# A change to a kernel

A Trainium2 kernel in raw Bass. Each change is traced through the code before it is run; then its result is given, and at the end why.

## The inputs

From the reference program:

~~~python
kernel_name = 'mk_decoder_preln_d1_seqx_r8_1c11e7'
~~~

The reference program's inputs, by name, type and shape:

~~~text
x: float32 [16, 256, 128]
ctx_1024: float32 [16, 1601, 128]
L0_attn_Wqkv: float32 [8, 24]
L0_attn_bqkv: float32 [24]
L0_attn_Wr: float32 [128, 128]
L0_attn_br: float32 [128]
L0_xattn_W: float32 [128, 128]
L0_xattn_b: float32 [128]
L0_ffn_gate_w: float32 [8, 128]
L0_ffn_gate_bias: float32 [8]
L0_ffn_w1: float32 [8, 256, 128]
L0_ffn_w2: float32 [8, 128, 256]
L0_ffn_w3: float32 [8, 256, 128]
L0_ffn_sw1: float32 [256, 128]
L0_ffn_sw2: float32 [128, 256]
L0_ffn_sw3: float32 [256, 128]
~~~

## The kernel

This version passes the check below. Parts that the changes do not touch are left out, as marked.

~~~python
from contextlib import ExitStack
import struct
import numpy as np
import concourse.bass as bass
from concourse import mybir
ALU = mybir.AluOpType
ACT = mybir.ActivationFunctionType
AX = mybir.AxisListType
F32 = mybir.dt.float32
F32R = mybir.dt.float32r
BF16 = mybir.dt.bfloat16
I32 = mybir.dt.int32
P = 128
B, S, D = 16, 256, 128
T = S // P
NT = B * T
H = 16
HE = D // H
HA = 2
HG = H // HA
# ... lines 21 to 36 left out
WS = NE * 2 * INTER // B
EPS = 1e-5
SCALE = float(1.0 / np.sqrt(np.float32(HE)))
NEG = -1.0e30
TOPK = 2
WIDE = 3
ROW = D + 2
REGION = B * S + 3 * P
PAIRS = (B * S * TOPK // P + E) // 2
SLOTS = 2 * PAIRS
SPARE = SLOTS - B * S * TOPK // P
SORTED = E * REGION + SPARE * P
DUMP = TOPK * B * S
# ... lines 50 to 57 stand in the diff
    with ExitStack() as stack:
        def sb(name, shape, dt=F32):
            return stack.enter_context(nc.sbuf_tensor(name, shape, dt))
        def sem(name):
            return stack.enter_context(nc.semaphore(name))
        ps = stack.enter_context(nc.psum_tensor("banks", [P, 8, 512], F32))
        dq = nc.dram_tensor("q_parts", [HA, 3, P // HA, S], BF16).ap()
        dk = nc.dram_tensor("k_stack", [HA, 6, P // HA, S], BF16).ap()
        dsort = nc.dram_tensor("sorted_rows", [SORTED, ROW], F32).ap()
        dy = nc.dram_tensor("routed_out", [DUMP, D], F32).ap()
        cst = sb("cst", [P, C_END])
        ident_bf = sb("ident_bf", [P, P], BF16)
        mask_bf = sb("mask_bf", [P, NG, P], BF16)
# ... lines 71 to 78 left out
        ident = cst[:, C_ID:C_ID + P]
        upper = cst[:, C_U:C_U + P]
        ones = cst[:, C_ONE:C_ONE + P]
        xall = sb("xall", [P, NT, D])
        st = sb("st", [P, T, 6])
        mv = sb("mv", [P, T, 2])
        rstd = sb("rstd", [P, 3, T])
        xn1, xn2 = sb("xn1", [P, T, D]), sb("xn2", [P, T, D])
        xb = sb("xb", [P, T, D])
        xn1T, xn2T = sb("xn1T", [P, S]), sb("xn2T", [P, S])
        st2 = sb("st2", [P, T, 6])
        mv2 = sb("mv2", [P, T, 2])
        rstd2 = sb("rstd2", [P, 3, T])
# ... lines 92 to 99 stand in the diff
        em = sb("em", [P, T, H])
        emc = [sb(f"emc{n}", [P, T, H]) for n in range(2)]
        mT = sb("mT", [3 * H, S], BF16)
        m_r = sb("m_r", [P, T, H])
        mq = sb("mq", [P, T, HA, 3, HG], BF16)
        sv = sb("sv", [P, T, D])
        emsv = [sb(f"emsv{n}", [P, T, D]) for n in range(2)]
        prob = [sb(f"prob{n}", [P, 3 * 512]) for n in range(2)]
        oT = sb("oT", [P, NG, S])
        den = sb("den", [P, T, H])
        rden = sb("rden", [P, T, H])
        num = sb("num", [P, T, D])
        on = sb("on", [P, T, D])
        onT = sb("onT", [P, S])
        q2 = sb("q2", [P, S])
        q2_hi, q2_lo = sb("q2_hi", [P, S], F32R), sb("q2_lo", [P, S], F32R)
        infoT = sb("infoT", [P, M])
        info_hi, info_lo = sb("info_hi", [P, MF3], F32R), sb("info_lo", [P, MF3], F32R)
        info_tail = sb("info_tail", [P, TAIL])
        info = sb("info", [P, NB, D])
        xprob = [sb(f"xprob{n}", [P, 7 * P]) for n in range(2)]
        xprobT = [sb(f"xprobT{n}", [P, 7, P]) for n in range(2)]
        xmax, xsum, xc, xcs, xw, xdiff = (sb(n, [P, 2 * T]) for n in ("xmax", "xsum", "xc", "xcs", "xw", "xdiff"))
        xmin, xden, xrec = (sb(n, [P, T]) for n in ("xmin", "xden", "xrec"))
        s = {n: sem(n) for n in (
# ... lines 125 to 131 stand in the diff
            "o_ps", "den_done", "rden_done", "num_done", "on_done", "onT_ps", "onT_sb", "wr_ps", "x2_done",
            "ln2_stats", "ln2_aggr", "ln2_eps", "ln2_rstd", "xn2_done", "xn2T_ps", "xn2T_sb", "q2_ps", "q2_sb", "q2_lo_done",
            "infoT_in", "info_hi_done", "info_lo_done",
            "xs_ps", "xmax_done", "xexp_done", "xt_ps", "xpv_ps", "xrec_done", "x3_done",
            "minus_half_done", "w2_in", "w13_hi_done", "w13_lo_done", "xt_sb", "xmin_done", "xdiff_done", "xc_done", "xw_step", "xden_done", "xw_done", "out_done")}
        def after(eng, name, count):
            if count > 0:
# ... lines 139 to 146 stand in the diff
        st3, mv3, rstd3 = sb("st3", [P, T, 6]), sb("mv3", [P, T, 2]), sb("rstd3", [P, 3, T])
        xn3 = sb("xn3", [P, T, D])
        tri_bf, ones_bf = sb("tri_bf", [P, P], BF16), sb("ones_bf", [P, P], BF16)
        logit, ex, biased = (sb(n, [P, T, E]) for n in ("logit", "ex", "biased"))
        above = sb("above", [P, T, E, E])
        order = sb("order", [P, T, E])
        lmax, esum, erec = (sb(n, [P, T]) for n in ("lmax", "esum", "erec"))
        wsum = sb("wsum", [P, T, TOPK])
        oh = sb("oh", [P, T, TOPK, E])
        oh_bf = sb("oh_bf", [P, T, E], BF16)
        ohw, ohr = sb("ohw", [P, T, TOPK, E]), sb("ohr", [P, T, TOPK, E])
        rank = sb("rank", [P, T, E])
        filled = sb("filled", [P, E])
# ... lines 160 to 165 left out
        past = parts[0:1].rearrange("p c z t -> p (c z t)").bitcast(F32)[:, 0:SLOTS * E].rearrange("p (n e) -> p n e", e=E)
        past_n = kst[0][0:1].rearrange("p g t -> p (g t)").bitcast(F32)[:, 0:SLOTS * E].rearrange("p (n e) -> p n e", e=E)
# ... lines 168 to 170 left out
        x3_hi, x3_lo = ([qst[n][:].rearrange("p g t -> p (g t)").bitcast(F32R)[:, z * GN:(z + 1) * GN] for n in range(2)] for z in range(2))
        sil = [prob[z][:, 2 * GN:3 * GN] for z in range(2)]
        h = [[prob[n][:, z * GN:(z + 1) * GN] for z in range(2)] for n in range(2)]
        sorted_in = [infoT[:, n * GT * ROW:(n + 1) * GT * ROW].rearrange("p (t r) -> p t r", r=ROW) for n in range(3)]
        sorted_in += [info[:].rearrange("p m d -> p (m d)")[:, n * GT * ROW:(n + 1) * GT * ROW].rearrange("p (t r) -> p t r", r=ROW)
                      for n in range(3)]
        xT_hi = [info_hi[:, n * GN:(n + 1) * GN] for n in range(2)]
        xT_lo = [info_lo[:, n * GN:(n + 1) * GN] for n in range(2)]
        gated = [xprob[n][:, 0:GN].rearrange("p (t i) -> p t i", t=2) for n in range(2)]
        hid = [xprobT[n][:].rearrange("p m n -> p (m n)")[:, 0:GN].rearrange("p (t i) -> p t i", t=2) for n in range(2)]
        hidT = [oT[:].rearrange("p n t -> p (n t)")[:, n * GN:(n + 1) * GN] for n in range(2)]
        routed = [vaug[0][:].rearrange("p t h e -> p (t h e)")[:, n * D:(n + 1) * D] for n in range(8)]
        back = [t[:, 0:E, :].rearrange("p e n -> p (e n)").bitcast(F32).rearrange("p (t d) -> p t d", d=D) for t in (w13_hi, w13_lo)]
        UP_BANKS, X_BANK, H_BANK = (0, 2), 5, 6
# ... lines 185 to 191 stand in the diff
            s[n] = sem(n)
        for n in range(NGR):
            s[f"home{n}"] = sem(f"home{n}_out")
            s[f"back{n}"] = sem(f"back{n}_in")
        def moe_pe(pe):
            def shared_up(g, z):
                if z == 0:
                    pe.wait_ge(s["x3_lo_done"], g + 1)
                if g == EARLY:
                    pe.wait_ge(s["shid_done"], PAIRS)
                else:
                    pe.wait_ge(s["h_done"], 2 * g - 1 + z)
                for half_w in range(2):
                    w = slice(half_w * INTER + z * P, half_w * INTER + (z + 1) * P)
                    for n, (a, b) in enumerate(((w13_hi, x3_hi), (w13_lo, x3_hi), (w13_hi, x3_lo))):
# ... lines 207 to 218 left out
            def early_up(g, z):
# ... lines 220 to 226 left out
                for half_w in range(2):
                    w = slice(half_w * INTER + z * P, half_w * INTER + (z + 1) * P)
                    for n, (a, b) in enumerate(((w13_hi, x3_hi), (w13_lo, x3_hi), (w13_hi, x3_lo))):
# ... lines 230 to 261 left out
            def sorted_up(q):
# ... lines 263 to 267 left out
                for t in range(2):
                    of = bass.ds(expert[2 * q + t], 1)
                    c = slice((2 * (q % 2) + t) * P, (2 * (q % 2) + t + 1) * P)
                    for n, (a, b) in enumerate(((xT_hi, w13_hi), (xT_lo, w13_hi), (xT_hi, w13_lo))):
# ... lines 272 to 292 left out
            def rest():
# ... lines 294 to 299 left out
                pe.wait_ge(s["filled_set"], B + 1)
                pe.wait_ge(s["x3_done"], 4 * B)
                pe.wait_ge(s["slots_done"], 1)
# ... lines 303 to 320 left out
        def moe_act(act):
            def shared_hi(g):
                if g < 2:
                    act.wait_ge(s["gamma_ps"], 12 * B)
# ... lines 325 to 381 left out
        def moe_dve(dve):
# ... lines 383 to 399 left out
            def final(n, ins):
                ins.then_inc(s["final"], 1)
                dve.wait_ge(s["final"], n)
            def slots():
                base, at = cst[0:1, C_REG:C_REG + E], cst[0:1, C_AT:C_AT + SLOTS]
                number = cst[0:1, C_SLOT:C_SLOT + SLOTS].unsqueeze(2).to_broadcast([1, SLOTS, E])
                dve.wait_ge(s["filled_set"], B + 1)
                dve.wait_ge(s["p_exp"], 12 * B)
                final(1, dve.scalar_tensor_tensor(tiles_i[:], filled[0:1, :], float(P - 1), base, ALU.add, ALU.subtract))
                final(2, dve.tensor_scalar(tiles_i[:], tiles_i[:], 7, None, ALU.logical_shift_right))
                final(3, dve.tensor_copy(tiles_f[:], tiles_i[:]))
                final(4, dve.tensor_tensor_scan(tiles_end[:], cst[0:1, C_ONE:C_ONE + E], tiles_f[:], 0.0, ALU.mult, ALU.add))
                final(5, dve.tensor_tensor(past, number, tiles_end[:].unsqueeze(1).to_broadcast([1, SLOTS, E]), ALU.is_ge))
                final(6, dve.tensor_tensor(past_n, past, tiles_f[:].unsqueeze(1).to_broadcast([1, SLOTS, E]), ALU.mult))
                final(7, dve.tensor_reduce(slot_e[:], past, AX.X, ALU.add))
                final(8, dve.tensor_reduce(slot_b[:], past_n, AX.X, ALU.add))
                dve.tensor_copy(expert_i[:], slot_e[:]).then_inc(s["slots_done"], 1)
                final(9, dve.scalar_tensor_tensor(slot_at[:], slot_e[:], float(REGION), at, ALU.mult, ALU.add))
                dve.scalar_tensor_tensor(from_i[:], slot_b[:], float(-P), slot_at[:], ALU.mult, ALU.add).then_inc(s["slots_done"], 1)
            def sorted_lo(g):
# ... lines 420 to 422 left out
                dve.tensor_tensor(xT_lo[g % 2], ps[:, X_BANK, :], xT_hi[g % 2].bitcast(F32), ALU.subtract).then_inc(s["sx_lo"], 1)
# ... lines 424 to 447 left out
        def moe_pool(pool):
# ... lines 449 to 454 left out
            def shared_lo(g):
# ... lines 456 to 458 left out
                pool.tensor_tensor(x3_lo[g % 2], x3T[:, g * GN:(g + 1) * GN], x3_hi[g % 2].bitcast(F32), ALU.subtract).then_inc(s["x3_lo_done"], 1)
# ... lines 460 to 465 left out
        block = stack.enter_context(nc.Block())
        STEPS = range(3, B)
        KINDS = (2, 0, 1)
        V_BANK, XT_BANK, MISC, A_BANK, G_BANK, O_BANK = 2, 3, 4, 5, 6, 7
        UNITS = [(t, hf) for t in range(T) for hf in range(2)]
        def bank_of(b, u):
            if u % 2 and b < WIDE:
                return G_BANK if b == 0 else 0
            return A_BANK
        def gamma_bank_of(b, u):
            if u % 2 and b < WIDE - 1:
# ... lines 477 to 479 left out
        def _(sp):
# ... lines 481 to 485 left out
            def later_inputs(i):
# ... lines 487 to 492 left out
                elif i == 3:
                    sp.wait_ge(s["pad_done"], 2)
                    sp.dma_start(dsort[E * REGION:SORTED, :].rearrange("(n p) r -> p n r", p=P),
                                 pad[:].unsqueeze(1).to_broadcast([P, SPARE, ROW])).then_inc(s["spare_out"], 16)
# ... lines 497 to 507 left out
            def load_info(b, hf):
                if live(b):
                    after(sp, "xpv_ps", 4 * b - 1 + hf)
                    if hf == 0:
                        sp.dma_start(info[:, 0:7, :], ctx_rows(b)[:, 0:7, :]).then_inc(s["info0_in"], 16)
                    else:
                        sp.dma_start(info[:, 7:MB, :], ctx_rows(b)[:, 7:MB, :]).then_inc(s["info1_in"], 16)
                        sp.dma_start(info[0:MR, MB, :], ctx[b, MF:M, :]).then_inc(s["info1_in"], 16)
            def blank_tails(l):
                if l == B - 2:
                    sp.wait_ge(s["pad_at_done"], 1)
                    sp.wait_ge(s["pad_done"], 2)
                    for e in range(E):
                        at = sp.value_load(pad_at[0:1, e:e + 1], min_val=0, max_val=E * REGION - 3 * P)
                        sp.dma_start(dsort[bass.ds(at, 3 * P), :].rearrange("(n p) r -> p n r", p=P),
                                     pad[:].unsqueeze(1).to_broadcast([P, 3, ROW])).then_inc(s["blank_out"], 16)
# ... lines 524 to 566 stand in the diff
                load_w13(0)
                later_inputs(-1)
# ... lines 569 to 596 stand in the diff
                load_infoT(B - 1)
                load_info(B - 2, 1)
                load_info(B - 1, 0)
                load_info(B - 1, 1)
                blank_tails(B - 2)
            begin()
            for i in STEPS:
                step(i)
            finish()
            def rows_at(g):
                return [sp.value_load(from_i[0:1, n:n + 1], min_val=0, max_val=SORTED - P) for n in range(GT * g, GT * g + GT)]
            sp.wait_ge(s["slots_done"], 2)
            first = rows_at(0)
            sp.wait_ge(s["spare_out"], 16)
            sp.wait_ge(s["blank_out"], 16 * E)
# ... lines 612 to 632 left out
                sp.dma_start(out_tiles[:, GT * g:GT * g + GT, :], xall[:, GT * g:GT * g + GT, :]).then_inc(s["out_done"], 16)
            sp.wait_ge(s["out_done"], 16 * NGR)
        @block.tensor
        def _(pe):
            pe.wait_ge(s["consts_in"], 16)
            pe.wait_ge(s["const_done"], 2)
            def keep_awake(n):
                for _ in range(n):
                    pe.matmul(ps[:, XT_BANK, :], lhsT=ident_bf[:], rhs=mask_bf[:].rearrange("p a b -> p (a b)"), start=True, stop=True)
            keep_awake(7)
            pe.wait_ge(s["weights_in"], 16 * 6)
            early_up, early_down, moe_rest = moe_pe(pe)
            def scores(b, u):
# ... lines 646 to 679 stand in the diff
                                   start=False, stop=True, skip_group_check=True))
                    m.then_inc(s["alpha_ps"], 1)
            def maxima_T(b):
                if not live(b):
                    return
                pe.wait_ge(s["msplit_step"], 4 * b + 4)
                if live(b - 4):
                    pe.wait_ge(s["rank_read"], 3 * (b - 4) + 1)
                    pe.wait_ge(s["filled_set"], b - 4 + 2)
                elif live(b - 2):
                    pe.wait_ge(s["q2_sb"], 2 * (b - 2) + 2)
                else:
                    pe.wait_ge(s["qk_sb"], 2 * (b + 1) + 2)
                for t in range(T):
                    mm = pe.matmul(ps[0:3 * H, MISC, t * P:(t + 1) * P], lhsT=mq[:, t].rearrange("p a c g -> p (a c g)"), rhs=ident_bf[:],
# ... lines 695 to 711 left out
            def out_T(b, t):
                if not live(b):
                    return
                if t == 0:
                    pe.wait_ge(s["oT_sb"], 2 * b + 2)
                    pe.wait_ge(s["mT_sb"], min(b + 2, B))
                    if live(b - 3):
                        pe.wait_ge(s["rank_read"], 3 * (b - 3) + 1)
                        pe.wait_ge(s["filled_set"], b - 3 + 2)
# ... lines 721 to 738 left out
            def value_sums(b):
# ... lines 740 to 742 left out
                v0, v1 = vaug[b % 2][:, 0, :, 0:HE], vaug[b % 2][:, 1, :, 0:HE]
                pe.matmul(ps[:, MISC, S:S + P], lhsT=upper, rhs=v0, start=True, stop=False)
                pe.matmul(ps[:, MISC, S:S + P], lhsT=ones, rhs=v1, start=False, stop=True)
                pe.matmul(ps[:, MISC, S + P:2 * S], lhsT=upper, rhs=v1, start=True, stop=True).then_inc(s["sv_ps"], 1)
            def norms_T(i):
# ... lines 748 to 755 left out
                elif live(l):
                    pe.wait_ge(s["q2_sb"], 2 * B)
                    pe.wait_ge(s["rank_read"], 3 * (l - 1) + 1)
                    pe.wait_ge(s["filled_set"], l - 1 + 2)
# ... lines 760 to 824 left out
            def cross_query(j):
                if not live(j):
                    return
                pe.wait_ge(s["xn2T_sb"], j + 1)
                pe.matmul(ps[:, MISC, 0:S], lhsT=wx_sb[:], rhs=xn2T[:], start=True, stop=True).then_inc(s["q2_ps"], 1)
            def ranks(i):
                j, l = i - 2, i - 4
                if not live(l):
                    return
                if live(j):
                    pe.wait_ge(s["q2_sb"], 2 * j + 2)
                else:
# ... lines 837 to 843 stand in the diff
                          rhs=oh_bf[:, 0, :].unsqueeze(1).to_broadcast([P, 2, E]), start=False, stop=False, skip_group_check=True)
                pe.matmul(ps[:, MISC, 2 * E:3 * E], lhsT=ones_bf[:], rhs=oh_bf[:, 1, :],
                          start=False, stop=True, skip_group_check=True).then_inc(s["rank_ps"], 1)
            def cross_scores(k, u):
                if not live(k):
                    return
                t, hf = UNITS[u]
                if u == 0:
                    pe.wait_ge(s["q2_lo_done"], k + 1)
                    if k == 0:
                        pe.wait_ge(s["alpha_max"], 12 * WIDE)
                        pe.wait_ge(s["p_exp"], 12 * (WIDE - 1))
# ... lines 856 to 860 left out
                q = slice(t * P, (t + 1) * P)
                pieces = ((0, 512), (512, H0)) if hf == 0 else ((H0, H0 + 512),)
                for c, (m0, m1) in enumerate(pieces):
                    for n, (a, b) in enumerate(((q2_hi, info_hi), (q2_hi, info_lo), (q2_lo, info_hi))):
# ... lines 865 to 883 left out
            def cross_values(k, u):
# ... lines 885 to 887 left out
                if u == 0:
                    after(pe, "x3_done", 4 * k)
                    pe.wait_ge(s["info0_in"], 16 * k + 16)
                if u == 1:
                    pe.wait_ge(s["info1_in"], 32 * k + 32)
                blocks, parts_of = halves(u)
                for z, part in enumerate(parts_of):
# ... lines 895 to 1126 left out
        def _(act):
# ... lines 1128 to 1182 left out
            def query_key(b):
                if live(b):
                    act.wait_ge(s["qk_ps"], b + 1)
                    after(act, "split_sub", 2 * b)
# ... lines 1187 to 1189 left out
            def split_cast(b, c):
                if not live(b):
                    return
                if c == 0:
                    after(act, "parts0_out", 64 * b)
                    after(act, "parts1_out", 64 * b)
                    act.wait_ge(s["qk_sb"], 2 * b + 2)
                else:
                    act.wait_ge(s["split_sub"], 2 * b + 1)
                act.copy(parts[:, c], (qk, qk_r)[c][:]).then_inc(s["split_cast"], 1)
            def write_second_parts():
                act.wait_ge(s["split_sub"], 2)
                act.dma_start(dq[1].rearrange("c p t -> p c t"), parts[64:P, :, 0, :]).then_inc(s["parts1_out"], 16)
                for c, (s0, s1) in enumerate(((0, 3), (3, 5), (5, 6))):
                    act.dma_start(dk[1, s0:s1].rearrange("c p t -> p c t"),
# ... lines 1205 to 1217 stand in the diff
                    act.wait_ge(s["w13_in"], 16 * b + 16)
                    w = w13_hi[:].rearrange("p e n -> p (e n)")
                    act.copy(w[:, b * WS:(b + 1) * WS], w13_raw[:]).then_inc(s["w13_hi_done"], 1)
            def on_T(j):
                if live(j):
                    act.wait_ge(s["onT_ps"], j + 1)
                    act.copy(onT[:], ps[:, MISC, 0:S]).then_inc(s["onT_sb"], 1)
            def xn2_T(j):
                if live(j):
                    act.wait_ge(s["xn2T_ps"], j + 1)
                    act.copy(xn2T[:], ps[:, MISC, 0:S]).then_inc(s["xn2T_sb"], 1)
            def cross_query(j):
# ... lines 1230 to 1250 left out
            def maxima_T(b):
                if live(b):
# ... lines 1253 to 1255 left out
                    act.copy(mT[:], ps[0:3 * H, MISC, 0:S]).then_inc(s["mT_sb"], 1)
# ... lines 1257 to 1271 left out
            def p_exp(b, v):
                if not live(b):
                    return
                n, kind = v // 3, KINDS[v % 3]
                act.wait_ge(s["gamma_ps"], 12 * b + v + 1)
                if v % 3 == 0 and n >= 2:
                    act.wait_ge(s["pv_ps"], NG * b + n - 1)
                act.activation(prob[n % 2][:, kind * 512:(kind + 1) * 512], ps[:, gamma_bank_of(b, v), :], ACT.Exp, scale=SCALE).then_inc(s["p_exp"], 1)
            def step(i):
# ... lines 1281 to 1287 left out
                split_cast(f, 0)
# ... lines 1289 to 1293 left out
                split_cast(f, 1)
# ... lines 1295 to 1324 left out
            def begin():
# ... lines 1326 to 1330 left out
                split_cast(0, 0)
                split_cast(0, 1)
# ... lines 1333 to 1341 left out
                split_cast(1, 0)
                split_cast(1, 1)
# ... lines 1344 to 1352 left out
                split_cast(2, 0)
# ... lines 1354 to 1356 left out
                split_cast(2, 1)
# ... lines 1358 to 1376 left out
                split_cast(3, 0)
                normalised2(0)
                p_exp(1, 6)
                split_cast(3, 1)
# ... lines 1381 to 1477 left out
                silu(2, 0)
                gate_logits(B - 1)
                gate_exp(B - 1)
                silu(2, 1)
                shared_hi(4)
                silu(3, 0)
                silu(3, 1)
                shared_hi(5)
            begin()
            for i in STEPS:
                step(i)
            finish()
# ... lines 1490 to 1500 stand in the diff
                if live(b):
                    after(dve, aggr, 2 * b)
                    for t in range(T):
                        dve.bn_stats(stt[:, t, :], xall[:, 2 * b + t, :]).then_inc(s[stats], 1)
                    dve.wait_ge(s[stats], 2 * b + 2)
                    after(dve, eps, 2 * b)
                    for t in range(T):
                        dve.bn_aggr(mvt[:, t, :], stt[:, t, :]).then_inc(s[aggr], 1)
            def statistics1(b):
                if b == 0:
                    dve.wait_ge(s["x_first_in"], 16)
                if b == 2 or b == 4:
# ... lines 1513 to 1522 left out
            def first_rest(c):
                dve.wait_ge(s["split_cast"], c + 1)
                if c == 0:
                    dve.tensor_tensor(qk_r[:], qk[:], parts[:, 0], ALU.subtract).then_inc(s["split_sub"], 1)
                else:
                    dve.tensor_tensor(parts[:, 2], qk_r[:], parts[:, 1], ALU.subtract).then_inc(s["split_sub"], 1)
            def alpha_max(b, u):
                if not live(b):
                    return
                n, kind = u // 3, u % 3
                dve.wait_ge(s["alpha_ps"], 12 * b + u + 1)
                bank = ps[:, bank_of(b, u), :]
                if kind == 0:
                    dve.tensor_reduce(mx[:, 0, 4 * n:4 * n + 4, 0], bank.rearrange("p (c n) -> p c n", c=4), AX.X, ALU.max
                                      ).then_inc(s["alpha_max"], 1)
                else:
                    h = 4 * n + 2 * (kind - 1)
                    dve.tensor_reduce(mx[:, 1, h:h + 2, 0], bank.rearrange("p (c n) -> p c n", c=2), AX.X, ALU.max).then_inc(s["alpha_max"], 1)
            def negative_maxima(b):
# ... lines 1542 to 1545 left out
                dve.tensor_reduce(negm[:], mx[:], AX.X, ALU.max, negate=True).then_inc(s["negm_done"], 1)
                m, r = (v[:].rearrange("p t (a g) -> p t a g", g=HG) for v in (negm, m_r))
                dve.wait_ge(s["negm_done"], b + 1)
                after(dve, "mT_ps", b)
                dve.tensor_reduce(mq[:, :, :, 0, :], m.unsqueeze(4), AX.X, ALU.max).then_inc(s["msplit_step"], 1)
                dve.wait_ge(s["msplit_step"], 4 * b + 1)
                dve.tensor_tensor(r, m, mq[:, :, :, 0, :], ALU.subtract).then_inc(s["msplit_step"], 1)
                dve.wait_ge(s["msplit_step"], 4 * b + 2)
                dve.tensor_reduce(mq[:, :, :, 1, :], r.unsqueeze(4), AX.X, ALU.max).then_inc(s["msplit_step"], 1)
                dve.wait_ge(s["msplit_step"], 4 * b + 3)
                dve.tensor_tensor(mq[:, :, :, 2, :], r, mq[:, :, :, 1, :], ALU.subtract).then_inc(s["msplit_step"], 1)
            def value_heads(b):
# ... lines 1558 to 1564 stand in the diff
            def cross_max(k, u):
                if live(k):
                    dve.wait_ge(s["xs_ps"], 4 * k + u + 1)
                    dve.tensor_reduce(xmax[:, u:u + 1], flat(0, HW[UNITS[u][1]]), AX.X, ALU.max, negate=True).then_inc(s["xmax_done"], 1)
            def cross_min(k):
                if live(k):
                    dve.wait_ge(s["xmax_done"], 4 * k + 4)
                    n2 = xmax[:].rearrange("p (t f) -> p t f", f=2)
                    dve.tensor_reduce(xmin[:], n2, AX.X, ALU.min).then_inc(s["xmin_done"], 1)
            def cross_rec(k):
                if live(k):
                    dve.wait_ge(s["xden_done"], k + 1)
# ... lines 1577 to 1590 left out
            def head_sums(j, t):
# ... lines 1592 to 1599 left out
                dve.tensor_tensor(den[:, t, :], o[:, :, HE], emc[j % 2][:, t, :], ALU.add).then_inc(s["den_done"], 1)
                dve.tensor_tensor(num[:, t, :].rearrange("p (h e) -> p h e", e=HE), o[:, :, 0:HE],
                                  emsv[j % 2][:, t, :].rearrange("p (h e) -> p h e", e=HE), ALU.add).then_inc(s["num_done"], 1)
# ... lines 1603 to 1616 left out
            def query_low(j):
                if live(j):
                    dve.wait_ge(s["q2_sb"], 2 * j + 2)
                    dve.tensor_tensor(q2_lo[:], q2[:], q2_hi[:].bitcast(F32), ALU.subtract).then_inc(s["q2_lo_done"], 1)
# ... lines 1621 to 1630 left out
            def choices(l):
# ... lines 1632 to 1639 left out
                route(l, 4, dve.tensor_tensor(above[:], biased[:].unsqueeze(2).to_broadcast([P, T, E, E]),
                                              biased[:].unsqueeze(3).to_broadcast([P, T, E, E]), ALU.subtract))
# ... lines 1642 to 1656 left out
            def places(l):
# ... lines 1658 to 1660 left out
                dve.wait_ge(s["filled_set"], l + 1)
# ... lines 1662 to 1664 left out
                dve.tensor_tensor(filled[:], filled[:], ps[:, MISC, T * E:(T + 1) * E], ALU.add).then_inc(s["filled_set"], 1)
                if l == B - 2:
                    dve.wait_ge(s["filled_set"], B)
                    dve.tensor_copy(pad_at[:], filled[0:1, :]).then_inc(s["pad_at_done"], 1)
# ... lines 1669 to 1837 left out
                slots()
                hidden(3, 0)
                add_shared(2)
                hidden(3, 1)
                add_shared(3)
            begin()
            for i in STEPS:
                step(i)
            finish()
            moe_rest()
        @block.gpsimd
        def _(pool):
# ... lines 1850 to 1855 stand in the diff
            pool.memset(pad[:], 0.0).then_inc(s["pad_done"], 1)
            pool.wait_ge(s["pad_done"], 1)
            pool.iota(pad[:, D + 1:D + 2].bitcast(I32), pattern=[[0, 1]], base=NOWHERE, channel_multiplier=0).then_inc(s["pad_done"], 1)
            pool.iota(home[:].rearrange("p k t -> p (k t)"), pattern=[[B * S, TOPK], [1, NT]], base=0, channel_multiplier=NT
                      ).then_inc(s["home_done"], 1)
            shared_lo, moe_rest = moe_pool(pool)
            def inverse_deviation(b, mvt, r, aggr, eps, rs, used):
                if live(b):
                    pool.wait_ge(s[aggr], 2 * b + 2)
                    after(pool, used, 2 * b)
                    pool.tensor_scalar(r[:, 0, :], mvt[:, :, 1], EPS, None, ALU.add).then_inc(s[eps], 1)
                    pool.tensor_scalar(r[:, 2, :], mvt[:, :, 0], -1.0, None, ALU.mult).then_inc(s[eps], 1)
                    pool.wait_ge(s[eps], 2 * b + 1)
# ... lines 1869 to 1878 left out
            def normal_heads(j):
                if live(j):
# ... lines 1881 to 1883 left out
                    pool.tensor_tensor(on[:].rearrange("p t (h e) -> p (t h) e", e=HE), num[:].rearrange("p t (h e) -> p (t h) e", e=HE),
                                       rden[:].rearrange("p t h -> p (t h)").unsqueeze(2).to_broadcast([P, T * H, HE]), ALU.mult
                                       ).then_inc(s["on_done"], 1)
            def split_rest(b, c):
                if live(b):
                    pool.wait_ge(s["split_cast"], 2 * b + c + 1)
                    if c == 0:
                        pool.tensor_tensor(qk_r[:], qk[:], parts[:, 0], ALU.subtract).then_inc(s["split_sub"], 1)
                    else:
                        pool.tensor_tensor(parts[:, 2], qk_r[:], parts[:, 1], ALU.subtract).then_inc(s["split_sub"], 1)
            def weights_lo(b):
                if live(b):
                    pool.wait_ge(s["w13_hi_done"], b + 1)
                    cols = slice(b * WS, (b + 1) * WS)
                    pool.tensor_tensor(w13_lo[:].rearrange("p e n -> p (e n)")[:, cols], w13_raw[:],
                                       w13_hi[:].rearrange("p e n -> p (e n)").bitcast(F32)[:, cols], ALU.subtract
                                       ).then_inc(s["w13_lo_done"], 1)
            def masked_sums(b):
                if live(b):
# ... lines 1903 to 1905 left out
                    pool.tensor_tensor(emc[b % 2][:].rearrange("p t h -> p (t h)"), em[:].rearrange("p t h -> p (t h)"),
                                       cst[:, C_CNT:C_CNT + T * H], ALU.mult).then_inc(s["emc_done"], 1)
                    pool.wait_ge(s["sv_sb"], b + 1)
                    pool.tensor_tensor(emsv[b % 2][:].rearrange("p t (h e) -> p (t h) e", e=HE), sv[:].rearrange("p t (h e) -> p (t h) e", e=HE),
                                       em[:].rearrange("p t h -> p (t h)").unsqueeze(2).to_broadcast([P, T * H, HE]), ALU.mult
                                       ).then_inc(s["emsv_done"], 1)
            def cross_diff(k):
                if live(k):
                    pool.wait_ge(s["xmin_done"], k + 1)
                    n2 = xmax[:].rearrange("p (t f) -> p t f", f=2)
                    pool.tensor_tensor(xdiff[:].rearrange("p (t f) -> p t f", f=2), xmin[:].unsqueeze(2).to_broadcast([P, T, 2]), n2,
                                       ALU.subtract).then_inc(s["xdiff_done"], 1)
# ... lines 1918 to 1929 left out
            def info_low(j, part):
                if live(j):
                    cols = (slice(0, H0), slice(H0, MF3))[part]
                    pool.wait_ge(s["info_hi_done"], 3 * j + part + 1)
                    pool.tensor_tensor(info_lo[:, cols], infoT[:, cols], info_hi[:, cols].bitcast(F32), ALU.subtract
                                       ).then_inc(s["info_lo_done"], 1)
            def masked(b, v):
                if not live(b):
                    return
                n, kind = v // 3, KINDS[v % 3]
                pool.wait_ge(s["p_exp"], 12 * b + v + 1)
                w = prob[n % 2][:, kind * 512:(kind + 1) * 512]
                w = w.rearrange("p (c q) -> p c q", c=2)[:, :, 0:P] if kind < 2 else w.rearrange("p (c q) -> p c q", c=4)
                pool.affine_select(out=w, in_=w, compare_op=ALU.is_gt, fill=0.0, base=0,
                                   pattern=[[0, 4 if kind == 2 else 2], [1, P]], channel_multiplier=-1).then_inc(s["p_masked"], 1)
            def row_inputs(l):
# ... lines 1946 to 1949 left out
                if l == 0:
                    pool.wait_ge(s["home_done"], 1)
                pool.tensor_copy(row[:, :, :, 0:D], xn3[:].unsqueeze(1).to_broadcast([P, TOPK, T, D])).then_inc(s["row_x"], 1)
                pool.tensor_copy(row[:, :, :, D + 1].bitcast(I32), home[:, :, 2 * l:2 * l + T]).then_inc(s["row_x"], 1)
            def send_rows(l):
# ... lines 1955 to 1959 left out
                if l == B - 1:
                    pool.wait_ge(s["blank_out"], 16 * E)
# ... lines 1962 to 2109 left out
def constants(bv, br, bq, bk, bx, gate_bias):
# ... lines 2111 to 2116 left out
    for t in range(T):
        c[:, C_CNT + t * H:C_CNT + (t + 1) * H] = S - (t * P + q)
# ... lines 2119 to 2128 left out
def kernel(**inputs):
# ... lines 2130 to 2133 left out
    heads = np.arange(H)
    wq, wk, wv = (np.zeros((P, P), np.float32) for _ in range(3))
    for h in heads:
        rows = slice(h * HE, (h + 1) * HE)
        col = (h // HG) * 64 + np.arange(HE) * HG + h % HG
        wq[rows, col] = wqkv[:, 0:HE]
        wk[rows, col] = wqkv[:, HE:2 * HE]
        wv[rows, rows] = wqkv[:, 2 * HE:]
    order = lambda b: np.tile(np.repeat(b, HG), HA)
    consts = constants(np.tile(bqkv[2 * HE:], H), a["L0_attn_br"], order(bqkv[0:HE]), order(bqkv[HE:2 * HE]), a["L0_xattn_b"],
# ... lines 2144 to 2156 left out
    args = [nc.dram_tensor(n, v.shape, mybir.dt.from_np(v.dtype), kind="ExternalInput").ap() for n, v in arrays.items()]
    out = nc.dram_tensor("out", (B, S, D), F32, kind="ExternalOutput").ap()
# ... lines 2159 to 2161 left out
~~~

## The check

Each version is built for the chip and then run in the instruction-level simulator with its race detector on. The run must end, and the outputs must be finite and agree with the reference within bounds. A version can fail by a data race, a semaphore race, a deadlock, NaN or inf, wrong values, a read of memory that it has not written, or a refusal by the build. The simulator fills memory that was never written with NaN and refuses most reads of bytes that still belong to an earlier tile.

## Change 1, to the kernel above

~~~diff
--- before.py
+++ after.py
@@ -50,8 +50,9 @@
 NOWHERE = 1 << 20
 SB = 6
 EARLY = 4
-QROWS = 48
-KROWS = 51
+PARTS_ROWS = 48
+AROWS = HA * PARTS_ROWS
+GROWS = AROWS + 3 * HA
 C_ID, C_MASK, C_U, C_ONE, C_CNT, C_BV, C_BR, C_BIAS, C_GB, C_REG, C_SLOT, C_AT, C_TIE, C_K, C_END = 0, 128, 256, 384, 512, 544, 672, 800, 804, 812, 820, 892, 964, 1028, 1044
 TWO_ONES = struct.unpack("f", struct.pack("HH", 0x3F80, 0x3F80))[0]
 def decoder_kernel(nc, x, ctx, ctxT, consts, wq, wk, wv, wr, wx, gate, w13, w2, out):
@@ -92,8 +93,8 @@
         qk = sb("qk", [P, 2, S])
         qk_r = sb("qk_r", [P, 2, S])
         parts = sb("parts", [P, 3, 2, S], BF16)
-        qst = [sb(f"qst{n}", [P, HG, S], BF16) for n in range(2)]
-        kst = [sb(f"kst{n}", [P, HG, S], BF16) for n in range(2)]
+        qst = [sb(f"qst{n}", [P, H, S], BF16) for n in range(2)]
+        kst = [sb(f"kst{n}", [P, HG, S], BF16) for n in range(3)]
         vaug = [sb(f"vaug{n}", [P, T, H, 32]) for n in range(2)]
         mx = sb("mx", [P, T, H, 2])
         negm = sb("negm", [P, T, H])
@@ -125,7 +126,7 @@
             "consts_in", "weights_in", "x_first_in", "x_in", "const_done", "pads_done", "w13_in",
             "ln1_stats", "ln1_aggr", "ln1_eps", "ln1_rstd", "xn1_done", "xb_done",
             "xn1T_ps", "xn1T_sb", "qk_ps", "v_ps", "qk_sb", "v_done",
-            "split_cast", "split_sub", "parts0_out", "parts1_out", "stack0_in", "stack1_in",
+            "split_cast", "split_sub", "parts0_out", "parts1_out", "k_in", "q0_in", "q1_in",
             "sv_ps", "sv_sb", "alpha_ps", "alpha_max", "negm_done", "mT_ps", "mT_sb",
             "msplit_step", "mrows0_in", "mrows1_in", "em_done", "emc_done", "emsv_done",
             "gamma_ps", "p_exp", "p_masked", "pv_ps", "oT_sb",
@@ -139,8 +140,10 @@
                 eng.wait_ge(s[name], count)
         def live(b):
             return 0 <= b < B
-        def rows_of(b, a):
-            return 64 * ((a + b) % HA)
+        def rows_of(a):
+            return slice(a * PARTS_ROWS, (a + 1) * PARTS_ROWS)
+        def heads_of(a):
+            return slice(a * HG, (a + 1) * HG)
         def flat(b0, n):
             return ps[:].rearrange("p b n -> p (b n)")[:, b0 * 512:b0 * 512 + n]
         x3T = sb("x3T", [P, NT * P])
@@ -185,7 +188,7 @@
         EARLY_BANKS = (5, 6)
         for n in ("ln3_stats", "ln3_aggr", "ln3_eps", "ln3_rstd", "xn3_done", "xn3T_ps", "xn3T_sb", "x3_hi_done", "x3_lo_done",
                   "lg_ps", "lg_sb", "route", "shifted", "ex_done", "weigh", "picked", "rank_ps", "rank_read", "row_x", "placed", "sent",
-                  "tri_done", "mx_zero", "pad_done", "home_done", "spare_out", "filled_set", "final", "slots_done", "blank_out", "pad_at_done", "info0_in", "info1_in", "x3_copied",
+                  "first_done", "pad_done", "home_done", "spare_out", "filled_set", "final", "slots_done", "blank_out", "pad_at_done", "info0_in", "info1_in", "x3_copied",
                   "up_ps", "silu_done", "h_done", "y_ps", "shared_done",
                   "in0", "in1", "in2", "in3", "in4", "in5", "sx_ps", "sx_hi", "sx_lo", "sup_ps", "sgate_done", "shid_done", "sT_ps", "sT_sb",
                   "sy_ps", "sy_sb", "sum_done"):
@@ -524,43 +527,53 @@
             def write_parts(b, a):
                 if live(b):
                     sp.wait_ge(s["split_sub"], 2 * b + 2)
-                    after(sp, f"stack{a}_in", 64 * b)
+                    after(sp, f"q{a}_in", 48 * b)
+                    after(sp, "k_in", 32 * b)
                     sp.dma_start(dq[a].rearrange("c p t -> p c t"), parts[64 * a:64 * a + 64, :, 0, :]).then_inc(s[f"parts{a}_out"], 16)
                     for c, (s0, s1) in enumerate(((0, 3), (3, 5), (5, 6))):
                         sp.dma_start(dk[a, s0:s1].rearrange("c p t -> p c t"),
                                      parts[64 * a:64 * a + 64, c, 1, :].unsqueeze(1).to_broadcast([64, s1 - s0, S])
                                      ).then_inc(s[f"parts{a}_out"], 16)
-            def load_stack(b, a):
+            def load_k(b, a):
+                if live(b):
+                    sp.wait_ge(s[f"parts{a}_out"], 64 * b + 64)
+                    if b < 3:
+                        sp.wait_ge(s["pads_done"], 5)
+                    else:
+                        sp.wait_ge(s["gamma_ps"], 12 * (b - 3) + 12)
+                    sp.dma_start(kst[b % 3][rows_of(a)].rearrange("r g t -> r (g t)"),
+                                 dk[a].rearrange("c (e g) t -> (c e) (g t)", e=HE)).then_inc(s["k_in"], 16)
+            def load_q(b, a):
                 if live(b):
                     sp.wait_ge(s[f"parts{a}_out"], 64 * b + 64)
                     if b < 2:
-                        sp.wait_ge(s["pads_done"], 4)
+                        sp.wait_ge(s["first_done"], b + 1)
                     else:
                         sp.wait_ge(s["gamma_ps"], 12 * (b - 2) + 6 * a + 6)
-                    r = rows_of(b, a)
-                    sp.dma_start(kst[b % 2][r:r + QROWS].rearrange("r g t -> r (g t)"),
-                                 dk[a].rearrange("c (e g) t -> (c e) (g t)", e=HE)).then_inc(s[f"stack{a}_in"], 16)
+                    r = a * PARTS_ROWS
                     for n in (3, 2, 1):
-                        sp.dma_start(qst[b % 2][r:r + n * HE].rearrange("r g t -> r (g t)"),
-                                     dq[a, 0:n].rearrange("c (e g) t -> (c e) (g t)", e=HE)).then_inc(s[f"stack{a}_in"], 16)
+                        sp.dma_start(qst[b % 2][r:r + n * HE, heads_of(a)].rearrange("r g t -> r (g t)"),
+                                     dq[a, 0:n].rearrange("c (e g) t -> (c e) (g t)", e=HE)).then_inc(s[f"q{a}_in"], 16)
                         r += n * HE
             def write_maxima(b):
                 if live(b):
                     sp.wait_ge(s["mT_sb"], b + 1)
                     for a in range(HA):
-                        q0 = rows_of(b, a) + QROWS
-                        sp.dma_start(qst[b % 2][q0:q0 + 3], mT[3 * HG * a:3 * HG * (a + 1)]).then_inc(s[f"mrows{a}_in"], 16)
+                        q0 = AROWS + 3 * a
+                        sp.dma_start(qst[b % 2][q0:q0 + 3, heads_of(a)], mT[3 * HG * a:3 * HG * (a + 1)]).then_inc(s[f"mrows{a}_in"], 16)
             def step(i):
                 f, g, j, k, l = i + 1, i - 1, i - 2, i - 3, i - 4
                 load_w13(f)
                 write_parts(f, 0)
-                load_stack(f, 0)
+                load_k(f, 0)
+                write_parts(f, 1)
+                load_k(f, 1)
+                load_q(f, 0)
                 write_maxima(i)
                 load_info(j, 0)
                 load_infoT(g)
                 load_info(j, 1)
-                write_parts(f, 1)
-                load_stack(f, 1)
+                load_q(f, 1)
                 blank_tails(k)
                 later_inputs(i)
             def begin():
@@ -569,28 +582,35 @@
                 load_infoT(0)
                 load_w13(1)
                 write_parts(0, 0)
-                load_stack(0, 0)
+                load_k(0, 0)
+                load_q(0, 0)
                 load_info(0, 0)
                 load_w13(2)
                 later_inputs(0)
                 write_parts(1, 0)
                 write_parts(1, 1)
-                load_stack(1, 0)
+                load_k(1, 0)
+                load_k(1, 1)
+                load_q(1, 0)
                 write_maxima(0)
-                load_stack(1, 1)
+                load_q(1, 1)
                 write_parts(2, 0)
-                load_stack(2, 0)
+                load_k(2, 0)
+                write_parts(2, 1)
+                load_k(2, 1)
+                load_q(2, 0)
                 write_maxima(1)
-                write_parts(2, 1)
-                load_stack(2, 1)
+                load_q(2, 1)
                 load_infoT(1)
                 write_parts(3, 0)
                 load_info(0, 1)
-                load_stack(3, 0)
+                load_k(3, 0)
+                write_parts(3, 1)
+                load_k(3, 1)
+                load_q(3, 0)
                 write_maxima(2)
-                write_parts(3, 1)
                 load_w13(3)
-                load_stack(3, 1)
+                load_q(3, 1)
                 later_inputs(2)
             def finish():
                 load_info(B - 2, 0)
@@ -646,34 +666,36 @@
                 old, n, kind = b - 1, u // 3, u % 3
                 a, h0 = n // 2, 4 * (n % 2)
                 alpha_bank, gamma_bank = ps[:, bank_of(b, u), :], ps[:, gamma_bank_of(old, u), :]
-                if live(b):
-                    if u % 6 == 0:
-                        pe.wait_ge(s[f"stack{a}_in"], 64 * b + 64)
-                    after(pe, "alpha_max", 12 * b + u - (b < WIDE))
+                for_heads = []
+                for c in range(4 if kind == 0 else 2):
+                    if kind == 0:
+                        for_heads.append((h0 + c, P, slice(0, P), slice(P, S), slice(0, P)))
+                    else:
+                        for_heads.append((h0 + 2 * (kind - 1) + c, S, slice(0, S), slice(0, P), slice(P, S)))
                 if live(old):
                     if u % 6 == 0:
                         pe.wait_ge(s[f"mrows{a}_in"], 16 * old + 16)
                         pe.wait_ge(s["alpha_max"], 12 * old + 12)
+                    if old == 0 and u == 0:
+                        pe.wait_ge(s["pads_done"], 5)
                     after(pe, "p_exp", 12 * old + u - (old < WIDE - 1 or old == B - 1))
                     if old == B - 1 and u == 1:
                         pe.wait_ge(s["alpha_max"], 12 * B)
-                r, ro = rows_of(b, a), rows_of(old, a)
-                q, k = qst[b % 2][r:r + QROWS], kst[b % 2][r:r + QROWS]
-                qo, ko = qst[old % 2][ro:ro + KROWS], kst[old % 2][ro:ro + KROWS]
-                for c in range(4 if kind == 0 else 2):
-                    if kind == 0:
-                        h, w, keys, olds, qs = h0 + c, P, slice(0, P), slice(P, S), slice(0, P)
-                    else:
-                        h, w, keys, olds, qs = h0 + 2 * (kind - 1) + c, S, slice(0, S), slice(0, P), slice(P, S)
-                    if live(b):
+                    q, k = qst[old % 2][0:GROWS, heads_of(a)], kst[old % 3][0:GROWS]
+                    for c, (h, w, keys, olds, qs) in enumerate(for_heads):
+                        mm = pe.matmul(gamma_bank[:, c * w:(c + 1) * w], lhsT=k[:, h, olds], rhs=q[:, h, olds if kind == 0 else slice(0, S)],
+                                       start=True, stop=True)
+                    mm.then_inc(s["gamma_ps"], 1)
+                if live(b):
+                    if u == 0:
+                        pe.wait_ge(s["k_in"], 32 * b + 32)
+                    if u % 6 == 0:
+                        pe.wait_ge(s[f"q{a}_in"], 48 * b + 48)
+                    after(pe, "alpha_max", 12 * b + u - (b < WIDE))
+                    q, k = qst[b % 2][0:AROWS, heads_of(a)], kst[b % 3][0:AROWS]
+                    for c, (h, w, keys, olds, qs) in enumerate(for_heads):
                         pe.matmul(alpha_bank[:, c * w:(c + 1) * w], lhsT=q[:, h, qs], rhs=k[:, h, keys], start=(c == 0), stop=False,
                                   skip_group_check=True)
-                    if live(old):
-                        mm = pe.matmul(gamma_bank[:, c * w:(c + 1) * w], lhsT=ko[:, h, olds], rhs=qo[:, h, olds if kind == 0 else slice(0, S)],
-                                       start=True, stop=True)
-                if live(old):
-                    mm.then_inc(s["gamma_ps"], 1)
-                if live(b):
                     m = (pe.matmul(alpha_bank, lhsT=ident_bf[:], rhs=mask_bf[:].rearrange("p a b -> p (a b)"), start=False, stop=True,
                                    skip_group_check=True) if kind == 0 else
                          pe.matmul(alpha_bank.rearrange("p (c n) -> p c n", c=2)[:, :, P:S], lhsT=ident_bf[:], rhs=mask_bf[:, 0:2, :],
@@ -837,7 +859,7 @@
                     pe.wait_ge(s["lg_sb"], l + 1)
                 pe.wait_ge(s["picked"], l + 1)
                 if l == 0:
-                    pe.wait_ge(s["tri_done"], 2)
+                    pe.wait_ge(s["first_done"], 4)
                 pe.matmul(ps[:, MISC, 0:2 * E], lhsT=tri_bf[:], rhs=oh_bf[:].rearrange("p t e -> p (t e)"),
                           start=True, stop=False, skip_group_check=True)
                 pe.matmul(ps[:, MISC, E:3 * E].rearrange("p (c e) -> p c e", c=2), lhsT=ones_bf[:],
@@ -1205,13 +1227,14 @@
                                   parts[64:P, c, 1, :].unsqueeze(1).to_broadcast([64, s1 - s0, S])).then_inc(s["parts1_out"], 16)
             def load_second_stack():
                 act.wait_ge(s["parts1_out"], 64)
-                act.wait_ge(s["pads_done"], 4)
-                r = rows_of(0, 1)
-                act.dma_start(kst[0][r:r + QROWS].rearrange("r g t -> r (g t)"),
-                              dk[1].rearrange("c (e g) t -> (c e) (g t)", e=HE)).then_inc(s["stack1_in"], 16)
+                act.wait_ge(s["pads_done"], 5)
+                act.dma_start(kst[0][rows_of(1)].rearrange("r g t -> r (g t)"),
+                              dk[1].rearrange("c (e g) t -> (c e) (g t)", e=HE)).then_inc(s["k_in"], 16)
+                act.wait_ge(s["first_done"], 1)
+                r = PARTS_ROWS
                 for n in (3, 2, 1):
-                    act.dma_start(qst[0][r:r + n * HE].rearrange("r g t -> r (g t)"),
-                                  dq[1, 0:n].rearrange("c (e g) t -> (c e) (g t)", e=HE)).then_inc(s["stack1_in"], 16)
+                    act.dma_start(qst[0][r:r + n * HE, heads_of(1)].rearrange("r g t -> r (g t)"),
+                                  dq[1, 0:n].rearrange("c (e g) t -> (c e) (g t)", e=HE)).then_inc(s["q1_in"], 16)
                     r += n * HE
             def weights_hi(b):
                 if live(b):
@@ -1490,11 +1513,13 @@
             moe_rest()
         @block.vector
         def _(dve):
+            for n in range(2):
+                dve.memset(qst[n][:].rearrange("p g t -> p (g t)").bitcast(F32), 0.0).then_inc(s["first_done"], 1)
             dve.wait_ge(s["consts_in"], 16)
-            dve.tensor_tensor(tri_bf[:], ones, upper, ALU.subtract).then_inc(s["tri_done"], 1)
-            dve.tensor_copy(ones_bf[:], ones).then_inc(s["tri_done"], 1)
-            dve.memset(mx[:], 0.0).then_inc(s["mx_zero"], 1)
-            dve.wait_ge(s["mx_zero"], 1)
+            dve.tensor_tensor(tri_bf[:], ones, upper, ALU.subtract).then_inc(s["first_done"], 1)
+            dve.tensor_copy(ones_bf[:], ones).then_inc(s["first_done"], 1)
+            dve.memset(mx[:], 0.0).then_inc(s["first_done"], 1)
+            dve.wait_ge(s["first_done"], 5)
             dve.tensor_copy(filled[:], cst[:, C_REG:C_REG + E]).then_inc(s["filled_set"], 1)
             hidden, add_shared, slots, moe_rest = moe_dve(dve)
             def statistics(b, stt, mvt, stats, aggr, eps):
@@ -1558,7 +1583,7 @@
                 if live(b):
                     dve.wait_ge(s["v_ps"], b + 1)
                     if b < 2:
-                        dve.wait_ge(s["pads_done"], 4)
+                        dve.wait_ge(s["pads_done"], 2)
                     dve.tensor_tensor(vaug[b % 2][:, :, :, 0:HE], ps[:, MISC, 0:S].rearrange("p (t h e) -> p t h e", t=T, e=HE),
                                       cst[:, C_BV:C_BV + D].rearrange("p (h e) -> p h e", e=HE).unsqueeze(1).to_broadcast([P, T, H, HE]),
                                       ALU.add).then_inc(s["v_done"], 1)
@@ -1850,6 +1875,7 @@
             pool.memset(minus_half[:], -0.5).then_inc(s["minus_half_done"], 1)
             for n in range(2):
                 pool.memset(vaug[n][:], 1.0).then_inc(s["pads_done"], 1)
+            for n in range(3):
                 pool.memset(kst[n][:].rearrange("p g t -> p (g t)").bitcast(F32), TWO_ONES).then_inc(s["pads_done"], 1)
             pool.wait_ge(s["minus_half_done"], 1)
             pool.wait_ge(s["consts_in"], 16)
~~~

### Trace

1. The diff, in order.
- Constants: QROWS/KROWS go; PARTS_ROWS=48, AROWS=96, GROWS=102.
- `qst` widens from HG=8 to H=16 heads (2 buffers); `kst` goes from 2 to 3 buffers.
- Semaphores: `stack0_in`, `stack1_in`, `tri_done`, `mx_zero` give way to `k_in`, `q0_in`, `q1_in`, `first_done`.
- `rows_of(a)` and `heads_of(a)` become slices.
- SP: `load_stack` splits into `load_k` and `load_q`, `write_maxima` targets rows 96+3a, and `step`/`begin` are reordered.
- PE `scores`: gamma runs before alpha over 102 and 96 rows. `ranks` waits `first_done` 4.
- ACT `load_second_stack` uses the new layout.
- DVE: two memsets of `qst`, and merged counts. `value_heads` waits `pads_done` 2.
- Pool: three `kst` memsets, `pads_done` total 5.

2. Arithmetic. HE=8, so the q loads fill 24+16+8=48 rows from 48a, only in `heads_of(a)`; k fills 6*8=48 rows from 48a, all 8 group slots. Alpha for a=1 reads `qst[..][0:96, 8:16]`: rows 0..47 are zero from the memset, rows 48..95 are q. The other group's keys are multiplied by zero. Gamma adds rows 96..101: k is 1.0 there, q holds maxima in 96+3a..98+3a and zeros in the other three. Both give the old sums as long as k is finite, which memset and loads ensure. `h` stays 0..7, matching both sliced views.

3. Who writes the zeros, and does anything overwrite them? `load_q` and `write_maxima` touch only `heads_of(a)` in their own rows, so the zeros survive to batch 15. `first_done` 1 and 2 are the two memsets. `load_q(b<2)` waits b+1; ACT waits 1 before its q loads; PE waits for those loads, so the memsets are ordered before it. `write_maxima(0)` and `(1)` follow the SP waits of `load_q(0,0)` and `load_q(1,0)`.

4. `first_done` counts: memset 1, memset 2, tri 3, ones 4, mx 5. PE waits 4, DVE waits 5. All come from one strict FIFO engine, so 4 cannot be met by another set.

5. `pads_done`: vaug 1..2, kst 3..5. `value_heads` waits 2, and both vaug fills are the first two. A Pool instruction completes when all eight cores finish and each core goes in order, so count 2 means those. K loads wait 5, and PE waits 5 before the first gamma reads rows 96..101.

6. Can `k_in` be filled by a later batch? The Trainium skill's DMA page warns of two in-flight DMAs sharing a semaphore. Batch b brings 32; PE waits 32b+32. `load_k(b+1,0)` sits behind `write_parts(b+1,0)`, which has `after(sp, "k_in", 32 * b)` for its own b, so batch 1 waits 32, batch 7 waits 224. No batch starts before the last is complete. Batch 0 gets 16 from SP and 16 from ACT, and only the sum 32 is awaited. `q{a}_in` works alike with 48 per batch.

7. Reuse of `kst`: `load_k(3)` waits `gamma_ps` 12, gamma of batch 0; `load_k(8)` waits 72, batch 5; `load_k(15)` waits 156, batch 12. Each is the former user of the same slot; its alpha came earlier on PE, whose matmuls complete in order. Closed.

8. Reuse of `qst`: `load_q(2,0)` waits 6, `load_q(2,1)` waits 12, `load_q(15,1)` waits 168. Gamma units 0..5 read only head half 0, so the half-wise release is right. `write_maxima(b)` follows `mT_sb` b+1, which follows PE work after gamma(b-2).

9. DRAM: `dk[a]` and `dq[a]` are rewritten only after `k_in` 32b and `q{a}_in` 48b, so the old reads are complete.

10. Deadlock on SP. In `begin`, `write_parts(2,1)` now precedes `write_maxima(1)`; it needs `split_sub` 6, which `write_parts(2,0)` already needed, and `q1_in` 96, from `load_q(1,1)` issued earlier. `load_q(2,0)` needs gamma 6, which needs the maxima of batch 0 and the k and q loads of batch 1 already queued. `load_k(3,0)` needs gamma 12. `load_q(3,0)` needs 18, which needs `mrows0_in` 32 and the q and k loads of batch 2 already queued. Middle, i=7: `load_k(8)` needs 72, `load_q(8,0)` needs 78, both before maxima(7) is required. At i=15, f=16 is not live. No cycle appears.

11. Gamma ahead of the `alpha_max` wait in `scores`: does it hit a bank still being read? Alpha of batch 0 used G_BANK for odd u, but gamma(0) waits `alpha_max` 12 at u=0. For the last batch it waits 192 at u=0. Lines 477 to 479 hide the odd early gamma bank; the old code already had gamma and alpha of one unit open together. `p_exp` waits for gamma are kept. Alpha still starts with c==0 in its own bank, and gamma groups open and close one by one.

12. Tail aliases. `past_n` lies in `kst[0]`, now batch 15's slot rather than 14's; `slots()` waits `p_exp` 192, so every gamma is done. `x3_hi`/`x3_lo` wait `gamma_ps` 192 and use the first 1024 words of a 2048-word row. Lines 168 to 170 are left out.

13. Space. Growth is 2*4096+4096=12288 bytes per partition. Printed tensors are large: xall 16384, x3T 16384, qst 16384, kst 12288, prob 12288; the two w13 arrays, whose declarations are left out, are roughly 36 KiB. A rough sum with guessed sizes for left-out names lands near 207 KiB, beneath the 208 KiB the Trainium skill gives, but the declarations in lines 71 to 78 and 160 to 165 are missing, so no total can be formed. This is the remaining doubt.

14. Operands: matmul bases are partition 0 with 96 or 102 rows, outputs at most 512 fp32, and the DVE memset is a plain SBUF write. All legal.

15. Weighing: no ordering or value fault stands. The riskiest new access is the load of `kst[b % 3]` against old gammas, closed by `sp.wait_ge(s["gamma_ps"], 12 * (b - 3) + 12)`; the main outside risk is a space refusal. The forecast is a pass.

Verdict before the run: it passes the check (chance of passing: 72 in 100).

### Result

The version passed the check. It also gave the right result on a Trainium2 chip.

## Why change 1 passed

A near version failed with a data race:

~~~text
RaceCondition: Serialization hazard (Pool instruction with Q7 core 6 writing SBUF partitions 96-111 then Pool instruction with Q7 core 0 writing SBUF partitions 96-111): the earlier instruction is Pool instruction #7 and engine Pool is only synchronized with Pool instructions through #4 when the current instruction issues; two Q7 cores both reading, or both writing, the same 16 SBUF partitions at the same time can corrupt data and hang the Pool engine (seen on trn2 hardware). Make the Pool engine wait for the earlier instruction's completion before it issues the current one.
Earlier instruction:
[cut]
~~~

From that version to this one:

~~~diff
--- before.py
+++ after.py
@@ -538,5 +538,7 @@
                 if live(b):
                     sp.wait_ge(s[f"parts{a}_out"], 64 * b + 64)
-                    if b >= 3:
+                    if b < 3:
+                        sp.wait_ge(s["pads_done"], 5)
+                    else:
                         sp.wait_ge(s["gamma_ps"], 12 * (b - 3) + 12)
                     sp.dma_start(kst[b % 3][rows_of(a)].rearrange("r g t -> r (g t)"),
@@ -1226,4 +1228,5 @@
             def load_second_stack():
                 act.wait_ge(s["parts1_out"], 64)
+                act.wait_ge(s["pads_done"], 5)
                 act.dma_start(kst[0][rows_of(1)].rearrange("r g t -> r (g t)"),
                               dk[1].rearrange("c (e g) t -> (c e) (g t)", e=HE)).then_inc(s["k_in"], 16)
@@ -1874,5 +1877,5 @@
                 pool.memset(vaug[n][:], 1.0).then_inc(s["pads_done"], 1)
             for n in range(3):
-                pool.memset(kst[n][AROWS:GROWS].rearrange("p g t -> p (g t)").bitcast(F32), TWO_ONES).then_inc(s["pads_done"], 1)
+                pool.memset(kst[n][:].rearrange("p g t -> p (g t)").bitcast(F32), TWO_ONES).then_inc(s["pads_done"], 1)
             pool.wait_ge(s["minus_half_done"], 1)
             pool.wait_ge(s["consts_in"], 16)
~~~

The riskiest place is the start partition of the Pool memsets. `pool.memset(vaug[n][:], 1.0)` and the following `kst` memsets stand with no wait between them. The rule, from the message, is that two Q7 cores must not write the same 16 partitions in unordered Pool instructions. Cores count from the operand's start partition.

The near version filled `kst[n][AROWS:GROWS]`, starting at partition 96. Core 0 then served 96-111, while core 6 of a start-0 instruction served those same partitions. The earlier instruction is likely a `vaug` memset and the current one likely the first `kst` memset; the cut message does not name the operands. This version fills `kst[n][:]` from partition 0, so core 6 serves 96-111 in both, and each core takes its own instructions in order.

The full fill also writes rows 0 to 95, which the k loads overwrite. Hence both loaders wait for all five fills: `sp.wait_ge(s["pads_done"], 5)` for `b < 3`, and `act.wait_ge(s["pads_done"], 5)` in `load_second_stack`. From batch 3 on, `gamma_ps` at `12 * (b - 3) + 12` frees the slot. The kernel before the change also filled `kst[n][:]` from partition 0, with a wait for its four fills.

The trace in hindsight. The forecast was right. Steps 5 and 7 carried the pass: five `pads_done` increments stand before the first k loads, and later loads wait for the gamma of batch b-3, 72 for batch 8 and 156 for batch 15. Step 5 used in-order cores for the `vaug` count but never asked whether neighbouring Pool fills give the same partitions to the same core, which is what the near version broke; step 14 checked the DVE memset alone. Step 13 rested on guessed sizes for left-out declarations, and the successful build settles that space doubt. Step 11 named left-out lines in the early gamma bank choice; the pass showed no conflict there.

To carry over. When a Pool fill is narrowed or widened, compare its start partition with those of neighbouring Pool instructions that have no wait between them, since the cores are counted from that start. When it is widened over rows that DMAs load, check that every loader waits for the fill.
